# Transformer layer: ternary-weight self-attention, context cross-attention, low-rank expert feed-forward

A Trainium2 kernel in raw Bass, and a series of changes to it. Each change is traced through the code, then its result is given.

The kernel runs in two halves, and `second_half` loops over `g`, one pair of heads per step, for `GP = NB * NPAIR` = 128 attention steps. In a step the tensor engine makes scores in `ps_s[e]`, the vector engine's `maxima` writes masked scores into `prob[:, g % 2, e]` and their minima into `negmax[:, g % 2, e]`, and the scalar engine takes exponentials in place and rounds them to float16 in `halves`. GPSIMD's `low_probabilities` writes the rounding remainder beside them, and the sync engine transposes `halves[:, g % 2]` into `probT[:, g % 2]` for `weighted_sums`. `prob`, `halves` and `probT` each have two slots, picked by `g % 2`. Within a half, all order between engines comes from hand-counted semaphores, among them `max_done`, `exp_done`, `prob_hi`, `prob_lo`, `probT_in` and `o_ready`.

## The inputs

The reference program's inputs, by name, type and shape:

~~~text
x: float32 [16, 256, 1024]
ctx_2048: float32 [16, 256, 1024]
L0_attn_w_q: float32 [1024, 1024]
L0_attn_w_k: float32 [1024, 1024]
L0_attn_w_v: float32 [1024, 1024]
L0_attn_w_o: float32 [1024, 1024]
L0_ffn_A: float32 [8, 64, 1024]
L0_ffn_B: float32 [8, 1024, 64]
L0_ffn_Wr: float32 [8, 1024]
L0_ffn_br: float32 [8]
~~~

## The kernel

This version passes the check below. Parts that the changes do not touch are left out, as marked.

~~~python
from contextlib import ExitStack
import numpy as np
import concourse.bass as bass
from concourse import mybir
F32 = mybir.dt.float32
F16 = mybir.dt.float16
BF16 = mybir.dt.bfloat16
ALU = mybir.AluOpType
ACT = mybir.ActivationFunctionType
AX = mybir.AxisListType
P = 128
NB = 16
T = 256
NT = T // P
D = 1024
DT = D // P
H = 16
HD = D // H
NPAIR = H // 2
GROUP = 128
NG = D // GROUP
BANK = 512
NJ = 3
PVW = HD + 2
E = 8
R = 64
ER = E * R
ERT = ER // P
MASK = -1e30
NO_SCORE = 3e38
W_SCALE = 256.0
E_SCALE = 64.0
LN_EPS = 1e-5
SCALE_EPS = 1e-8
# ... lines 35 to 44 left out
IDENT_DONE = 4
def split_product(pe, out, lhs, rhs, n_tiles, part=None):
    for a in part or range(n_tiles):
        for k, (i, j) in enumerate(((0, 1), (1, 0), (0, 0))):
            last = pe.matmul(out, lhs(i, a), rhs(j, a), start=a == 0 and k == 0,
                             stop=a == n_tiles - 1 and k == 2)
    return last
# ... lines 52 to 63 left out
def masked_scores(dve, scores, least, bank, mask, scale, done):
    for n, cols, hidden in ((0, slice(0, P), mask[:, P:2 * P]), (1, slice(P, 3 * P), mask[:])):
        dve.tensor_tensor_reduce(scores[:, cols], bank[:, cols], hidden, scale, NO_SCORE,
                                 ALU.add, ALU.min, least[:, n:n + 1]).then_inc(done, 1)
def exponentials(act, prob, least):
    act.activation(prob[:, 0:P], prob[:, 0:P], ACT.Exp, scale=-1.0, bias=least[:, 0:1])
    return act.activation(prob[:, P:3 * P], prob[:, P:3 * P], ACT.Exp, scale=-1.0,
                          bias=least[:, 1:2])
# ... lines 72 to 79 left out
def program(nc, x, ctx, w_q, w_k, w_v, w_o, A, B, Wr, br, rope_cos, rope_sin, out):
    scratch = nc.dram_tensor("after_self_attention", (NB, T, D), F32, kind="Internal").ap()
    queries = nc.dram_tensor("queries", (NB, NT, P, 2 * D), F16, kind="Internal").ap()
    with ExitStack() as st:
        def sb(name, shape, dt=F32):
            return st.enter_context(nc.sbuf_tensor(name, shape, dt))
        ident = sb("ident", [P, P])
        mask = sb("mask", [P, 2 * P])
        ps_j = [st.enter_context(nc.psum_tensor(f"ps_j{k}", [P, BANK], F32)) for k in range(NJ)]
        ps_s = [st.enter_context(nc.psum_tensor(f"ps_s{k}", [P, BANK], F32)) for k in range(2)]
        ps_t = [st.enter_context(nc.psum_tensor(f"ps_t{k}", [P, BANK], F32)) for k in range(2)]
        ps_o = st.enter_context(nc.psum_tensor("ps_o", [P, BANK], F32))
# ... lines 92 to 97 left out
        yT_last = st.enter_context(nc.semaphore("yT_last"))
# ... lines 99 to 101 left out
def second_half_inputs(nc, st, name, between):
    def sb(what, shape, dt=F32):
        return st.enter_context(nc.sbuf_tensor(f"{what}_{name}", shape, dt))
# ... lines 105 to 109 left out
def self_attention(nc, consts, banks, mats, rope_cos, rope_sin, x, scratch, queries, A, B, Wr, br,
                   ctx, begun, yT_last):
    st = ExitStack()
    def sb(name, shape, dt=F32):
        return st.enter_context(nc.sbuf_tensor(name, shape, dt))
# ... lines 115 to 118 left out
    NBANK = len(ps_j)
# ... lines 120 to 141 left out
    NS = 4
# ... lines 143 to 147 left out
    def staging(name, slots, pairs):
        with ExitStack() as tmp:
            return [tmp.enter_context(nc.sbuf_tensor(f"{n}_{name}", shape, dt)) for n, shape, dt in
# ... lines 151 to 163 left out
    GP = NB * NPAIR
    SCORES, SUMS = 1, 2
# ... lines 166 to 178 left out
    GEND = GP + 4
# ... lines 180 to 186 left out
    NQKV = 3 * DT
    def tiles_at(g, k):
        return [number[c] for c in made[g][k:k + 1]] if g in made else []
# ... lines 190 to 195 left out
    NX = 2 * ERT + DT + 1
    experts = {GP: list(range(3)), GP + 1: list(range(3, 10)), GP + 2: list(range(10, NX + 4))}
    def experts_at(g):
        return [("w", 0, c) for c in experts.get(g, [])]
# ... lines 200 to 207 left out
    NM = NT * NB
# ... lines 209 to 225 left out
    def in_xin(c):
        return c[1] != 1 if c[0] == "x" else c[1] in (NM - 3, NM - 1)
    def tile(c):
        return xin[:] if in_xin(c) else xres[:].rearrange("p k i -> p (k i)")
    def before(c):
        users = [o for o in splits if in_xin(o) == in_xin(c)]
        return users[users.index(c) - 1 if c in users else -1]
    def bank(c):
        return ps_j[place[c] % NBANK]
    def ready(c):
        return place[c] + 1
    with st:
        def sem(name):
            return st.enter_context(nc.semaphore(name))
# ... lines 240 to 294 left out
        def freed(c):
            if c[0] == "qk":
                return raw_done, c[1] + 1
            k = place[c] % NBANK
            return j_free[k], len([o for o in order[k:place[c] + 1:NBANK] if o[0] != "qk"])
        def x_transposed(m):
            b = m // 2
            return xT_in[b % 2], 32 * (b // 2) + 16 * (m % 2) + 16
        def transposed(c):
            return x_transposed(c[1]) if c[0] == "x" else (q2T_in, 16 * (c[1] + 1))
        def sum_loaded(m):
            return res_in[m % 2], 16 * (m // 2 + 1)
        def sum_stored(m):
            return x1_out[m % 2], 16 * (m // 2 + 1)
        def weights_loaded(n):
            if n < NQKV:
                return w_in[n % NS], 16 * (n // NS + 1)
            return wo_in[n % 2], 16 * ((n - NQKV) // 2 + 1)
        def weights_transposed(n):
            return wT_in[n % 2], 16 * (n // 2 + 1)
        def half_transposed(n, i):
            return woT_in[i], 16 * (n - NQKV + 1)
# ... lines 317 to 325 left out
        def bank_of(c):
            to = halves_of(c)[0]
            n = to.shape[1] * to.shape[2]
            return bank(("w", 0, c))[:, 0:n].rearrange("p (a n) -> p a n", a=to.shape[1])
        def factor(c):
            return E_SCALE if c < NX else 1.0
        @block.sync
        def _(sp):
# ... lines 334 to 375 left out
            def load_x(m):
                sp.wait_ge(x_lo, split[before(("x", m))] + 1)
                sp.dma_start(xin[:], x_t[m]).then_inc(x_in, 16)
            def transpose_tile(c):
# ... lines 380 to 386 left out
                else:
                    if b > 1:
                        sp.wait_ge(j_ready, ready(("qk", NPAIR * (b - 1) - 1, 0)))
                    to = xT[:, b % 2, :, :, bass.ts(m % 2, P)].rearrange("p i a q -> p (i a) q")
                sp.dma_start_transpose(to, xh[:].rearrange("p i d -> p (i d)")) \
                    .then_inc(transposed(c)[0], 16)
            def store_queries(m):
                sp.wait_ge(*transposed(("q", m)))
                sp.dma_start(q_t[m], q2T[:].rearrange("p a q -> p (a q)")).then_inc(q_out, 16)
            def load_sum(m):
                sp.wait_ge(x_lo, split[before(("q", m))] + 1)
                sp.dma_start(tile(("q", m)), x_t[m]).then_inc(sum_loaded(m)[0], 16)
            def store_sum(m):
                for j in (0, 1):
                    sp.wait_ge(*freed(("o", m // 2, 2 * (m % 2) + j)))
                sp.dma_start(scr_t[m], tile(("q", m))).then_inc(sum_stored(m)[0], 16)
            def transpose_y(b):
                sp.wait_ge(y_lo, NPAIR * b + NPAIR)
                if b > 0:
                    sp.wait_ge(j_ready, ready(("o", b - 1, 3)))
                else:
                    for i in range(2):
# ... lines 409 to 423 left out
            def transpose_probabilities(g):
                sp.wait_ge(prob_lo, 2 * g + 2)
                if g > 0:
                    sp.wait_ge(o_ready, g)
                sp.dma_start_transpose(
                    probT[:].rearrange("p e i k q -> p (e i k) q"),
                    halves[:].rearrange("p e i n -> p (e i n)")).then_inc(probT_in, 16)
            for m in range(NT):
                sp.dma_start(tile(("x", m)), x_t[m]).then_inc(x_first[m], 16)
# ... lines 433 to 477 left out
        def _(pe):
            def claim(c):
                if place[c] >= NBANK:
                    pe.wait_ge(*freed(order[place[c] - NBANK]))
                return bank(c)
            def queries_and_keys(g):
# ... lines 484 to 492 left out
                split_product(pe, to[:, T:2 * T], lambda i, a: wkT[:, i, a, bass.ts(s, P)],
                              lambda i, a: xT[:, b % 2, i, a, :], DT).then_inc(j_ready, 1)
            def scores(g):
                pe.wait_ge(qk_done, g + 1)
# ... lines 497 to 500 left out
            def weighted_sums(g):
# ... lines 502 to 508 left out
                for e in range(2):
                    last = weights_times_values(pe, ps_o[:, e],
                                                lambda i, k: probT[:, e, i, k], v, 2 * t + e)
                last.then_inc(o_ready, 1)
            def product_of_values(c):
                b, j = c[1], c[2]
# ... lines 515 to 519 left out
                split_product(pe, to[:], lambda i, a: xT[:, b % 2, i, a, bass.ts(j // 2, P)],
                              lambda i, a: wvT[:, i, a, bass.ts(j % 2, BANK)], DT) \
                    .then_inc(j_ready, 1)
            def out_projection(c):
                b, j = c[1], c[2]
# ... lines 525 to 529 left out
                split_product(pe, to[:], lambda i, a: yT[:, i, a, bass.ts(j // 2, P)],
                              lambda i, a: woT[:, i, a, bass.ts(j % 2, BANK)], DT) \
                    .then_inc(j_ready, 1)
            def expert_transposes(c):
                to = claim(("w", 0, c))
# ... lines 535 to 552 left out
                else:
                    if c == NX:
                        pe.wait_ge(kv_in, 16)
                    for a in range(2):
                        for n in range(NT):
                            last = pe.transpose(to[:, bass.ts(a * NT + n, P)],
                                                kv[:, n, bass.ts(2 * (c - NX) + a, P)], ident[:])
                last.then_inc(j_ready, 1)
            pe.wait_ge(zeroed, 3)
            for g in range(GEND):
# ... lines 563 to 577 left out
        def _(act):
            def scaled_rows(n):
# ... lines 580 to 584 left out
                for i, scale in ((0, scaleW), (1, low)):
                    if n > NQKV:
                        act.wait_ge(*half_transposed(n - 1, i))
                    for g in range(NG):
                        cols = bass.ts(g, GROUP)
                        last = act.activation(rows[:, i, cols], sign[:, cols], ACT.Copy,
                                              scale=scale[:, n % NS, g:g + 1])
                    last.then_inc(halved, 1)
            def high_ahead(c):
                act.wait_ge(j_ready, ready(("w", 0, c)))
                act.activation(halves_of(c)[0], bank_of(c), ACT.Copy, scale=factor(c)) \
                    .then_inc(ahead_hi, 1)
# ... lines 597 to 602 left out
            def high_tile(c):
                act.wait_ge(ln_done, norm[c] + 1)
                if split[c] > 0:
                    act.wait_ge(*transposed(splits[split[c] - 1]))
                act.activation(xh[:, 0], tile(c), ACT.Copy).then_inc(x_hi, 1)
            def high_values(c):
                b, j = c[1], c[2]
                act.wait_ge(j_ready, ready(c))
                if b > 0:
                    act.wait_ge(o_ready, NPAIR * (b - 1) + 4 * (j % 2) + 4)
                act.activation(v[:, 0, j // 2, bass.ts(j % 2, H // 2), 0:HD],
                               bank(c)[:].rearrange("p (h d) -> p h d", d=HD),
                               ACT.Copy, scale=1.0 / W_SCALE).then_inc(v_hi, 1)
            def high_y(g):
                b, t = g // NPAIR, g % NPAIR
                act.wait_ge(y_done, g + 1)
                if t == 0 and b > 0:
                    act.wait_ge(yT_in, 32 * b)
                act.activation(yh[:, :, 0, bass.ts(t, P)], y[:, g % 2], ACT.Copy).then_inc(y_hi, 1)
            def projection(g):
                act.wait_ge(j_ready, ready(("qk", g, 0)))
                if g > 1:
                    act.wait_ge(qk_done, g - 1)
                act.activation(raw[:, g % 2].rearrange("p w n -> p (w n)"), bank(("qk", g, 0))[:],
                               ACT.Copy, scale=1.0 / W_SCALE).then_inc(raw_done, 1)
            def probabilities(g):
                for e in range(2):
                    act.wait_ge(max_done, 4 * g + 2 * e + 2)
                    exponentials(act, prob[:, e], negmax[:, e]).then_inc(exp_done, 1)
                    act.wait_ge(exp_done, 2 * g + e + 1)
                    if g > 0:
                        act.wait_ge(probT_in, 16 * g)
                    act.activation(halves[:, e, 0, :], prob[:, e], ACT.Copy) \
                        .then_inc(prob_hi, 1)
            for n in range(len(made[-1])):
                if n < NT:
# ... lines 639 to 662 left out
        def _(pool):
            def reciprocal_root(c):
                pool.wait_ge(ln_stat, 4 * norm[c] + 4)
                pool.tensor_tensor(rstd[:], rstd[:], minus_half[:], ALU.pow).then_inc(ln_pow, 1)
            def low_first_values(n):
                pool.wait_ge(first_hi, n + 1)
                if n == 0:
                    pool.memset(v2[:, 0, 0, :, :, HD:HD + 1], 1.0)
                    pool.memset(v2[:, 0, 1, :, :, HD:HD + 1], 0.0)
                pool.tensor_tensor(v2[:, 0, 1, n, :, 0:HD],
                                   kv[:, n].rearrange("p (h d) -> p h d", d=HD),
                                   v2[:, 0, 0, n, :, 0:HD], ALU.subtract)
            def low_tile(c):
                pool.wait_ge(x_hi, split[c] + 1)
                pool.tensor_tensor(xh[:, 1], tile(c), xh[:, 0], ALU.subtract).then_inc(x_lo, 1)
            def sines(g):
                pool.wait_ge(swapped[g % 2], 64 * (g // 2 + 1))
                pool.tensor_tensor(swp[:], swp[:],
                                   sin[:].unsqueeze(1).broadcast_to([P, 2, T]), ALU.mult) \
                    .then_inc(sin_done, 1)
            def low_y(g):
                pair = bass.ts(g % NPAIR, P)
                pool.wait_ge(y_hi, g + 1)
                pool.tensor_tensor(yh[:, :, 1, pair], y[:, g % 2], yh[:, :, 0, pair],
                                   ALU.subtract).then_inc(y_lo, 1)
            def low_probabilities(g):
                for e in range(2):
                    pool.wait_ge(prob_hi, 2 * g + e + 1)
                    pool.tensor_tensor(halves[:, e, 1, :], prob[:, e],
                                       halves[:, e, 0, :],
                                       ALU.subtract).then_inc(prob_lo, 1)
            make_identity(pool, ident, mask, consts_done)
            pool.memset(minus_half[:], -0.5).then_inc(zeroed, 1)
            pool.memset(v[:, 0, :, :, HD:HD + 1], 1.0).then_inc(zeroed, 1)
            pool.memset(v[:, 1, :, :, HD:HD + 1], 0.0).then_inc(zeroed, 1)
            pool.wait_ge(zeroed, 3)
            for c in norms[0:3]:
                reciprocal_root(c)
                if c in splits[0:2]:
                    low_tile(c)
            pool.wait_ge(tables_in, 32)
            for g in range(GEND):
                if 0 <= g - SCORES < GP:
                    sines(g - SCORES)
                if 0 <= g - SUMS - 1 < GP:
                    low_y(g - SUMS - 1)
                if g in stats_at:
                    reciprocal_root(stats_at[g])
                if 0 <= g - SCORES < GP:
                    low_probabilities(g - SCORES)
                if g in split_at:
                    low_tile(split_at[g])
                for n in range(NT) if g == GP + 1 else ():
                    low_first_values(n)
        @block.vector
        def _(dve):
            def ternary(n):
# ... lines 720 to 734 left out
                dve.tensor_tensor(low[:, u, :], scaleW[:, u, :], high[:, u, :],
                                  ALU.subtract).then_inc(low_done, 1)
                before = n - 2 if n < NQKV else n - 1
                for to, k, side in ((below, 1, ALU.is_lt), (sign, 0, ALU.is_gt)):
# ... lines 739 to 743 left out
                dve.wait_ge(compared, 2 * n + 2)
                dve.tensor_tensor(sign, sign, below, ALU.subtract).then_inc(signs, 1)
            def tile_stats(c):
                n, divisor = norm[c], HD ** 0.5 if c[0] == "q" else 1.0
# ... lines 748 to 762 left out
            def norm_apply(c):
# ... lines 764 to 766 left out
                dve.tensor_scalar(tile(c), tile(c), mv[:, 0:1], rstd[:],
                                  ALU.subtract, ALU.mult).then_inc(ln_done, 1)
            def low_values(c):
                b, j = c[1], c[2]
                heads = bass.ts(j % 2, H // 2)
                dve.wait_ge(v_hi, values.index(c) + 1)
                dve.scalar_tensor_tensor(
                    v[:, 1, j // 2, heads, 0:HD],
                    bank(c)[:].rearrange("p (h d) -> p h d", d=HD),
                    1.0 / W_SCALE, v[:, 0, j // 2, heads, 0:HD],
                    ALU.mult, ALU.subtract).then_inc(freed(c)[0], 1)
            def low_ahead(c):
                dve.wait_ge(ahead_hi, c + 1)
# ... lines 780 to 782 left out
            def add_projection(c):
                m = 2 * c[1] + c[2] // 2
                z = tile(("q", m))[:, bass.ts(c[2] % 2, BANK)]
                dve.wait_ge(j_ready, ready(c))
                dve.wait_ge(*sum_loaded(m))
                dve.scalar_tensor_tensor(z, bank(c)[:], 1.0 / W_SCALE, z, ALU.mult, ALU.add) \
                    .then_inc(freed(c)[0], 1)
            def maxima(g):
                for e in range(2):
                    dve.wait_ge(s_ready, 2 * g + e + 1)
                    if g > 0:
                        dve.wait_ge(prob_lo, 2 * g + e - 1)
                    masked_scores(dve, prob[:, e], negmax[:, e], ps_s[e], mask, -HD ** -0.5,
                                  max_done)
            def rotated(g):
# ... lines 798 to 808 left out
                dve.wait_ge(qk_hi, g + 1)
                dve.tensor_tensor(qk[:, 1], z, qk[:, 0], ALU.subtract).then_inc(qk_done, 1)
            def normalised(g):
                dve.wait_ge(o_ready, g + 1)
                dve.reciprocal(rinv[:], ps_o[:, :, :, HD]).then_inc(recip_done, 1)
                if g > 1:
                    dve.wait_ge(y_lo, g - 1)
                dve.wait_ge(recip_done, g + 1)
                dve.tensor_tensor(
                    y[:, g % 2].rearrange("p n (e d) -> p e n d", e=2),
                    ps_o[:, :, :, 0:HD], rinv[:].unsqueeze(3).broadcast_to([P, 2, NT, HD]),
                    ALU.mult).then_inc(y_done, 1)
# ... lines 821 to 857 left out
def second_half(nc, consts, banks, scratch, queries, ctx, begun, left, yT_last, out):
# ... lines 859 to 861 left out
    NBANK = len(ps_j)
# ... lines 863 to 865 left out
    def sb(name, shape, dt=F32):
        return st.enter_context(nc.sbuf_tensor(name, shape, dt))
    def sem(name):
        return st.enter_context(nc.semaphore(name))
# ... lines 870 to 873 left out
    GP = NB * NPAIR
    SUMS = 3
    FIRST, SECOND = range(DT // 2), range(DT // 2, DT)
    EXTRA = ((("h", 0, 2, SECOND),),
# ... lines 878 to 884 left out
    GEND = NPAIR * (NB + 2)
    HIGH_AHEAD = ((), (), (), (("t", 0, 2),), (("k", 2, -1), ("k", 3, -1)), (),
                  tuple(("x", k, 1) for k in range(4)), ())
    HIGH_BEHIND = ((), (), (), (("k", 0, -1), ("k", 1, -1)), (("t", 1, 2),), (), (), ())
    LAST = ((("h", 0, 2),),
            (),
            (("h", 1, 2),),
            (("t", 0, 2), ("k", 0, -1), ("k", 1, -1)),
            (("k", 2, -1), ("k", 3, -1), ("t", 1, 2), ("e", 0, 2)),
            (("e", 1, 2),),
            tuple(("x", k, 1) for k in range(4)) + (("e", 2, 2),),
            (("e", 3, 2), ("gate", 0, 1)))
    PARTS = 13
    woT, yT, sums = left
    out_parts = {g: [(u // DT, u % DT) for u in range(2 * NT * DT * (g - 1) // PARTS,
                                                      2 * NT * DT * g // PARTS)]
                 for g in range(1, PARTS + 1)}
    out_added = {max(g for g in out_parts if j in [c[0] for c in out_parts[g]]): j
                 for j in range(2 * NT)}
    def listed(table, g):
        return [(c[0], g // NPAIR - c[2], c[1]) + c[3:] for c in table[g % NPAIR]
                if 0 <= g // NPAIR - c[2] < NB]
    order = []
    for g in range(GEND):
        order += [("o", NB - 1, j) for j, a in out_parts.get(g, []) if a == 0]
        order += [c[0:3] for c in listed(EXTRA, g) if c[3] is not SECOND]
    place = {c: n for n, c in enumerate(order)}
    with st:
        aT, bT, kv, rT, bias, rank_of, kT, qT0, v = begun[0:9]
        qT1, x1, x2_0, hg = second_half_inputs(
            nc, st, "kept", (("qT1", [P, NT, 2 * D], F16), ("x1", [P, 2, NT, D]),
                             ("x2_0", [P, NT, D]), ("hg", [P, NT, ER])))[9:]
        qT = [qT0, qT1]
        q_stats = sb("q_stats", [P, NT, 2, 6])
        q_mv = sb("q_mv", [P, NT, 2])
        q_rstd = sb("q_rstd", [P, NT])
        x3 = sb("x3", [P, NT, D])
        prob = sb("prob2", [P, 2, 2, 3 * P])
        halves = sb("halves2", [P, 2, 2, 2, 3 * P], F16)
        probT = sb("probT2", [P, 2, 2, 2, 3, P], F16)
        negmax = sb("negmax2", [P, 2, 2, NT])
        rinv = sb("rinv2", [P, 2, NT])
        stats_x2 = sb("stats_x2", [P, NT, 2, 6])
        mv = sb("mv2", [P, NT, 2])
        rstd = sb("rstd2", [P, NT])
        nothing = sb("nothing2", [P, 1])
        minus_mean = sb("minus_mean", [P, NT])
        offset = sb("offset", [P, NT])
        minus_half = sb("minus_half2", [P, NT])
        logit = sb("logit", [P, NT, E])
        top = sb("top", [P, NT])
        gap = sb("gap", [P, NT, E])
        gexp = sb("gexp", [P, NT, E])
        rank = sb("rank", [P, NT, E])
        best = sb("best", [P, NT])
        total = sb("total", [P, NT])
        weight = sb("weight", [P, NT])
        onehot = sb("onehot", [P, NT, E])
        gate = sb("gate", [P, NT, E])
        x2_1 = sb("x2_1", [P, NT, D])
        sb("unused", [P, 2 * D])
        x3T = sb("x3T", [P, 2, DT, T], F16)
        x2 = [x2_0, x2_1, sb("x2_2", [P, NT, D])]
        hT = sb("hT", [P, 2, NT, ERT, P], F16)
        q_last = sb("q_last", [P, NT, D])
        qh_last = sb("qh_last", [P, NT, 2, D], F16)
        ctx_in, x1_in = sem("ctx_in"), sem("x1_in")
        sums_out = sem("sums_out")
        out_ready = sem("out_ready")
        q_last_in = sem("q_last_in")
        q_stat = sem("q_stat")
        q_pow = sem("q_pow")
        q_norm = sem("q_norm")
        q_hi = sem("q_hi")
        q_lo = sem("q_lo")
        qT_in = [sem(f"qT_in{k}") for k in range(2)]
        out_done = [sem(f"out_done{k}") for k in range(3)]
        j_ready = sem("j_ready2")
        j_free = [sem(f"j_free2_{k}") for k in range(NBANK)]
        hi_done = sem("hi_done2")
        v_hi = sem("v_hi2")
# ... lines 966 to 977 left out
        ln_pow = sem("ln_pow2")
        ln_done = sem("ln_done2")
        gate_done = sem("gate_done")
        gating = sem("gating")
        l_ready = sem("l_ready")
        l_read = sem("l_read")
        gap_exp = sem("gap_exp")
        zeroed = sem("zeroed2")
        block = st.enter_context(nc.Block())
        def bank(c):
            return ps_j[place[c] % NBANK]
        def ready(c):
            return len([o for o in order[:place[c] + 1] if o[0] != "o"])
        def freed(c):
            return j_free[place[c] % NBANK], place[c] // NBANK + 1
        def halves_done(c):
            return len([o for o in order[:place[c] + 1] if o[0] in "kxt"])
        def transposed(g):
            return probT_in[g % 2], 16 * (g // 2 + 1)
        @block.sync
        def _(sp):
            def transpose_probabilities(g):
                sp.wait_ge(prob_lo, g + 1)
                if g > 1:
                    sp.wait_ge(o_ready, g - 1)
                sp.dma_start_transpose(
                    probT[:, g % 2].rearrange("p e i k q -> p (e i k) q"),
                    halves[:, g % 2].rearrange("p e i n -> p (e i n)")) \
                    .then_inc(transposed(g)[0], 16)
            def store(f):
                for j in range(4):
                    sp.wait_ge(*freed(("e", f, j)))
                sp.dma_start(out_t[f], x2[f % 3][:]).then_inc(out_done[f % 3], 16)
            def transpose_last_queries(n):
                sp.wait_ge(q_lo, n + 1)
                sp.dma_start_transpose(qT[(NB - 1) % 2][:, n].rearrange("p (a q) -> p a q", q=P),
                                       qh_last[:, n].rearrange("p i d -> p (i d)")) \
                    .then_inc(q_last_in, 16)
            def store_sum(n):
                for j in (2 * n, 2 * n + 1):
                    sp.wait_ge(*freed(("o", NB - 1, j)))
                sp.dma_start(x_t[NB - 1][:, n], sums[n]).then_inc(sums_out, 16)
            sp.dma_start(kv[:], ctx_t[1]).then_inc(ctx_in, 16)
            sp.dma_start(x1[:, 0], x_t[0]).then_inc(x1_in, 16)
            for g in range(GP):
                b, s = g // NPAIR, g % NPAIR
                if s == 1 and 0 < b < NB - 1:
                    sp.wait_ge(j_ready, ready(("k", b, 3)))
                    sp.wait_ge(v_done, 2 * b)
                    sp.dma_start(kv[:], ctx_t[b + 1]).then_inc(ctx_in, 16)
                if s == 0 and b >= 3:
                    store(b - 3)
                if g - 1 in out_added and out_added[g - 1] % 2:
                    store_sum(out_added[g - 1] // 2)
                if s == 2 and b + 2 < NB:
                    if b > 0:
                        sp.wait_ge(s_ready, H * b)
                    sp.dma_start(qT[(b + 1) % 2][:], q_t[b + 1]).then_inc(qT_in[(b + 1) % 2], 16)
                if s == 4 and b + 1 < NB:
                    if b > 0:
                        sp.wait_ge(x2_done, NPAIR * b)
                    if b == NB - 2:
                        sp.wait_ge(sums_out, 16 * NT)
                    sp.dma_start(x1[:, (b + 1) % 2], x_t[b + 1]).then_inc(x1_in, 16)
                if b == NB - 2 and s >= NPAIR - NT:
                    transpose_last_queries(s - (NPAIR - NT))
                transpose_probabilities(g)
            for f in range(NB - 3, NB):
                store(f)
            for k in range(3):
                sp.wait_ge(out_done[k], 16 * len(range(k, NB, 3)))
        @block.tensor
        def _(pe):
            def claim(c):
                if place[c] >= NBANK:
                    pe.wait_ge(*freed(order[place[c] - NBANK]))
                return bank(c)
            def transposes(src, c):
                to = claim(c)
                for a in range(2):
                    for n in range(NT):
                        last = pe.transpose(to[:, bass.ts(a * NT + n, P)],
                                            src[:, n, bass.ts(2 * c[2] + a, P)], ident[:])
                last.then_inc(j_ready, 1)
            def scores(g):
                b, t = g // NPAIR, g % NPAIR
# ... lines 1064 to 1075 left out
            def weighted_sums(g):
# ... lines 1077 to 1082 left out
                for e in range(2):
                    last = weights_times_values(pe, ps_o[:, e],
                                                lambda i, k: probT[:, g % 2, e, i, k],
                                                v[:, b % 2], 2 * t + e)
                last.then_inc(o_ready, 1)
            def logits(f):
                pe.wait_ge(*freed(("x", f, 3)))
                pe.wait_ge(y_done, min(NPAIR * (f + 2) - 1 - SUMS, GP))
                for n in range(NT):
                    last = split_product(pe, ps_l[:, n],
                                         lambda i, a: x3T[:, i, a, bass.ts(n, P)],
                                         lambda i, a: rT[:, i, a, :], DT)
                last.then_inc(l_ready, 1)
            def hidden(f, n, part):
                to = claim(("h", f, n)) if part is FIRST else bank(("h", f, n))
                last = split_product(pe, to[:], lambda i, a: x3T[:, i, a, bass.ts(n, P)],
                                     lambda i, a: aT[:, i, a, :], DT, part)
                if part is SECOND:
                    last.then_inc(j_ready, 1)
            def hidden_transposes(f, n):
                to = claim(("t", f, n))
                pe.wait_ge(*freed(("h", f, n)))
                for a in range(ERT):
                    last = pe.transpose(to[:, bass.ts(a, P)], hg[:, n, bass.ts(a, P)], ident[:])
                last.then_inc(j_ready, 1)
            def expert_out(f, j):
                n, half = j // 2, j % 2
                to = claim(("e", f, j))
                pe.wait_ge(*freed(("t", f, n)))
                split_product(pe, to[:], lambda i, a: hT[:, i, n, a, :],
                              lambda i, a: bT[:, i, a, bass.ts(half, BANK)], ERT) \
                    .then_inc(j_ready, 1)
            def out_projection(j, a):
                to = claim(("o", NB - 1, j)) if a == 0 else bank(("o", NB - 1, j))
                if (j, a) == (0, 0):
                    pe.wait_ge(yT_last, 16 * NT)
                last = split_product(pe, to[:], lambda i, a: yT[:, i, a, bass.ts(j // 2, P)],
                                     lambda i, a: woT[:, i, a, bass.ts(j % 2, BANK)], DT, (a,))
                if a == DT - 1:
                    last.then_inc(out_ready, 1)
            pe.wait_ge(zeroed, 3 + E)
            for g in range(GEND):
                if g < GP:
                    scores(g)
                if g % NPAIR == NPAIR - 1 and 0 <= g // NPAIR - 1 < NB:
                    logits(g // NPAIR - 1)
                if 0 <= g - SUMS < GP:
                    weighted_sums(g - SUMS)
                for j, a in out_parts.get(g, []):
                    out_projection(j, a)
                for kind, b, k, part in listed(EXTRA, g):
                    if kind == "k":
# ... lines 1135 to 1146 left out
        def _(act):
            def high(dst, c):
                act.wait_ge(j_ready, ready(c))
                act.activation(dst, bank(c)[:], ACT.Copy).then_inc(hi_done, 1)
            def pair(k):
                return slice(2 * k, 2 * k + 2)
# ... lines 1153 to 1158 left out
            def values(b, n):
# ... lines 1160 to 1162 left out
                act.activation(v[:, b % 2, 0, n, :, 0:HD],
                               kv[:, n].rearrange("p (h d) -> p h d", d=HD),
                               ACT.Copy).then_inc(v_hi, 1)
            def norm_apply(f, a):
                act.wait_ge(ln_pow, 2 * f + 2)
                if f > 0:
                    act.wait_ge(j_ready, ready(("x", f - 1, 3)))
                act.activation(x3[:, a, :], x2[f % 3][:, a, :], ACT.Identity,
                               scale=rstd[:, a:a + 1], bias=offset[:, a:a + 1]) \
                    .then_inc(ln_done, 1)
            def gate_exp(f):
                act.wait_ge(gating, 7 * f + 2)
                act.activation(gexp[:], gap[:], ACT.Exp).then_inc(gap_exp, 1)
            def probabilities(g):
                for e in range(2):
                    act.wait_ge(max_done, 4 * g + 2 * e + 2)
                    exponentials(act, prob[:, g % 2, e], negmax[:, g % 2, e]) \
                        .then_inc(exp_done, 1)
                act.wait_ge(exp_done, 2 * g + 2)
                if g > 1:
                    act.wait_ge(*transposed(g - 2))
                act.activation(halves[:, g % 2, :, 0, :], prob[:, g % 2], ACT.Copy) \
                    .then_inc(prob_hi, 1)
            def high_last_queries(n):
                act.wait_ge(q_norm, n + 1)
                act.activation(qh_last[:, n, 0], q_last[:, n], ACT.Copy).then_inc(q_hi, 1)
            for g in range(GEND):
                r, s = g // NPAIR, g % NPAIR
                if s == 5 and 0 <= r - 1 < NB:
                    norm_apply(r - 1, 1)
                for c in listed(HIGH_AHEAD, g):
                    high(high_of(c), c)
                if g < GP:
                    probabilities(g)
                for c in listed(HIGH_BEHIND, g):
# ... lines 1198 to 1209 left out
        def _(pool):
            def reciprocal_root(n):
                pool.wait_ge(ln_stat, 8 * n + 8)
                pool.tensor_tensor(rstd[:], rstd[:], minus_half[:], ALU.pow) \
                    .then_inc(ln_pow, 1)
                pool.wait_ge(ln_pow, 2 * n + 1)
                pool.tensor_tensor(offset[:], minus_mean[:], rstd[:], ALU.mult) \
                    .then_inc(ln_pow, 1)
            def values(b, n):
                pool.wait_ge(v_hi, 2 * b + n - 1)
                pool.tensor_tensor(v[:, b % 2, 1, n, :, 0:HD],
                                   kv[:, n].rearrange("p (h d) -> p h d", d=HD),
                                   v[:, b % 2, 0, n, :, 0:HD], ALU.subtract) \
                    .then_inc(v_done, 1)
            def residual(g):
                b, t = g // NPAIR, g % NPAIR
                if t == 0:
                    pool.wait_ge(x1_in, 16 * (b + 1))
                pool.wait_ge(y_done, g + 1)
                pair = bass.ts(t, P)
                pool.tensor_tensor(x2[b % 3][:, :, pair], x2[b % 3][:, :, pair],
                                   x1[:, b % 2, :, pair], ALU.add).then_inc(x2_done, 1)
            def low_probabilities(g):
                pool.wait_ge(prob_hi, g + 1)
                pool.tensor_tensor(halves[:, g % 2, :, 1, :], prob[:, g % 2],
                                   halves[:, g % 2, :, 0, :], ALU.subtract).then_inc(prob_lo, 1)
            pool.memset(minus_half[:], -0.5).then_inc(zeroed, 1)
            pool.memset(v[:, 1, 0, :, :, HD:HD + 1], 1.0).then_inc(zeroed, 1)
            pool.memset(v[:, 1, 1, :, :, HD:HD + 1], 0.0).then_inc(zeroed, 1)
            for e in range(E):
                pool.memset(rank_of[:, e:e + 1], float(E - e)).then_inc(zeroed, 1)
            pool.wait_ge(zeroed, 3 + E)
            def last_root():
                pool.wait_ge(q_stat, 3 * NT + 1)
                pool.tensor_tensor(q_rstd[:], q_rstd[:], minus_half[:], ALU.pow) \
                    .then_inc(q_pow, 1)
            def low_last_queries(n):
                pool.wait_ge(q_hi, n + 1)
                pool.tensor_tensor(qh_last[:, n, 1], q_last[:, n], qh_last[:, n, 0],
                                   ALU.subtract).then_inc(q_lo, 1)
            for g in range(GEND):
                r, s = g // NPAIR, g % NPAIR
                if s == 4 and 0 <= r - 1 < NB:
                    reciprocal_root(r - 1)
                if r == NB - 2 and s == NPAIR - NT:
                    last_root()
                if 0 <= g - SUMS < GP:
                    residual(g - SUMS)
                if g < GP:
                    low_probabilities(g)
                if r == NB - 2 and s >= NPAIR - NT:
                    low_last_queries(s - (NPAIR - NT))
                if s == 7 and r + 1 < NB:
                    values(r + 1, 0)
                if s == 0 and 1 <= r < NB:
                    values(r, 1)
        @block.vector
        def _(dve):
            def half_stats(f, j):
                for a in range(NT):
                    dve.bn_stats(stats_x2[:, a, j, :], x2[f % 3][:, a, bass.ts(j, BANK)]) \
                        .then_inc(ln_stat, 1)
# ... lines 1272 to 1283 left out
            def low(dst, hi, c):
                dve.wait_ge(hi_done, halves_done(c))
                src = bank(c)[:].rearrange("p (a n) -> p a n", a=hi.shape[1])
                dve.tensor_tensor(dst, src, hi, ALU.subtract).then_inc(freed(c)[0], 1)
            def low_pair(to, c):
                a = slice(2 * c[2], 2 * c[2] + 2)
                low(to[:, 1, a, :], to[:, 0, a, :], c)
            def add_expert_out(f, j):
                c = ("e", f, j)
                z = x2[f % 3][:, j // 2, bass.ts(j % 2, BANK)]
                dve.wait_ge(j_ready, ready(c))
                dve.scalar_tensor_tensor(z, bank(c)[:], 1.0 / (E_SCALE * R), z,
                                         ALU.mult, ALU.add).then_inc(freed(c)[0], 1)
# ... lines 1297 to 1304 left out
            def gate_first(f):
# ... lines 1306 to 1308 left out
                dve.tensor_tensor(gap[:], logit[:], top[:].unsqueeze(2).broadcast_to([P, NT, E]),
                                  ALU.subtract).then_inc(gating, 1)
                dve.wait_ge(gating, 7 * f + 2)
                dve.scalar_tensor_tensor(rank[:], gap[:], 0.0,
# ... lines 1313 to 1327 left out
            def gated(f, n):
                c = ("h", f, n)
                dve.wait_ge(j_ready, ready(c))
                if n == 0:
                    dve.wait_ge(gate_done, f + 1)
                dve.tensor_tensor(hg[:, n].rearrange("p (e r) -> p e r", e=E),
                                  bank(c)[:].rearrange("p (e r) -> p e r", e=E),
                                  gate[:, n].unsqueeze(2).broadcast_to([P, E, R]),
                                  ALU.mult).then_inc(freed(c)[0], 1)
            def maxima(g):
                for e in range(2):
                    dve.wait_ge(s_ready, 2 * g + e + 1)
                    if g > 1:
                        dve.wait_ge(prob_lo, g - 1)
                    masked_scores(dve, prob[:, g % 2, e], negmax[:, g % 2, e], ps_s[e], mask,
                                  -1.0, max_done)
            def normalised(g):
                b, t = g // NPAIR, g % NPAIR
                dve.wait_ge(o_ready, g + 1)
                dve.reciprocal(rinv[:], ps_o[:, :, :, HD]).then_inc(recip_done, 1)
                if t == 0 and b > 2:
                    dve.wait_ge(out_done[b % 3], 16 * (b // 3))
                dve.wait_ge(recip_done, g + 1)
                dve.tensor_tensor(
                    x2[b % 3][:, :, bass.ts(t, P)].rearrange("p n (e d) -> p e n d", e=2),
                    ps_o[:, :, :, 0:HD],
                    rinv[:].unsqueeze(3).broadcast_to([P, 2, NT, HD]),
                    ALU.mult).then_inc(y_done, 1)
# ... lines 1356 to 1363 left out
                for n in range(NT):
                    dve.bn_aggr(q_mv[:, n, :], q_stats[:, n]).then_inc(q_stat, 1)
                dve.wait_ge(q_stat, 3 * NT)
                dve.tensor_scalar(q_rstd[:], q_mv[:, :, 1], LN_EPS, float(HD), ALU.add,
                                  ALU.mult).then_inc(q_stat, 1)
            def last_queries(n):
                dve.wait_ge(q_pow, 1)
                dve.tensor_scalar(q_last[:, n], x1[:, (NB - 1) % 2, n], q_mv[:, n, 0:1],
                                  q_rstd[:, n:n + 1], ALU.subtract, ALU.mult).then_inc(q_norm, 1)
            def add_projection(j):
                c = ("o", NB - 1, j)
                z = sums[j // 2][:, bass.ts(j % 2, BANK)]
                dve.wait_ge(out_ready, j + 1)
                dve.scalar_tensor_tensor(z, bank(c)[:], 1.0 / W_SCALE, z, ALU.mult, ALU.add) \
                    .then_inc(freed(c)[0], 1)
            dve.wait_ge(zeroed, 3 + E)
            for g in range(GEND):
                r, s = g // NPAIR, g % NPAIR
                if g < GP:
                    maxima(g)
                if r == NB - 2 and s >= NPAIR - NT:
                    last_queries(s - (NPAIR - NT))
                if s == 7 and 0 <= r - 1 < NB:
                    biased_logits(r - 1)
                if 0 <= g - SUMS < GP:
# ... lines 1389 to 1415 left out
def rope_tables():
# ... lines 1417 to 1420 left out
    cos = np.tile(np.cos(angle), (4, 1))
    sin = np.concatenate([-np.sin(angle), np.sin(angle)] * 2)
    return cos.astype(np.float32), sin.astype(np.float32)
INPUTS = ("x", "ctx_2048", "L0_attn_w_q", "L0_attn_w_k", "L0_attn_w_v", "L0_attn_w_o",
          "L0_ffn_A", "L0_ffn_B", "L0_ffn_Wr", "L0_ffn_br")
def kernel(**inputs):
# ... lines 1427 to 1432 left out
    aps = [nc.dram_tensor(name, a.shape, F32, kind="ExternalInput").ap()
           for name, a in arrays.items()]
    out = nc.dram_tensor("out", (NB, T, D), F32, kind="ExternalOutput").ap()
# ... lines 1436 to 1439 left out
~~~

## The check

Each version is built for the chip and then run in the instruction-level simulator with its race detector on. The run must end, and the outputs must be finite and agree with the reference within bounds. A version can fail by a data race (a PSUM bank conflict among them), a semaphore race, a deadlock, NaN or inf, wrong values, a read of memory that it has not written, or a refusal by the build. The simulator fills memory that was never written with NaN and refuses most reads of bytes that still belong to an earlier tile.

## Change 1, to the kernel above

~~~diff
--- before.py
+++ after.py
@@ -997,7 +997,7 @@
         @block.sync
         def _(sp):
             def transpose_probabilities(g):
-                sp.wait_ge(prob_lo, g + 1)
+                sp.wait_ge(prob_lo, 2 * g + 2)
                 if g > 1:
                     sp.wait_ge(o_ready, g - 1)
                 sp.dma_start_transpose(
@@ -1178,11 +1178,11 @@
                     act.wait_ge(max_done, 4 * g + 2 * e + 2)
                     exponentials(act, prob[:, g % 2, e], negmax[:, g % 2, e]) \
                         .then_inc(exp_done, 1)
-                act.wait_ge(exp_done, 2 * g + 2)
-                if g > 1:
-                    act.wait_ge(*transposed(g - 2))
-                act.activation(halves[:, g % 2, :, 0, :], prob[:, g % 2], ACT.Copy) \
-                    .then_inc(prob_hi, 1)
+                    act.wait_ge(exp_done, 2 * g + e + 1)
+                    if g > 1:
+                        act.wait_ge(*transposed(g - 2))
+                    act.activation(halves[:, g % 2, e, 0, :], prob[:, g % 2, e], ACT.Copy) \
+                        .then_inc(prob_hi, 1)
             def high_last_queries(n):
                 act.wait_ge(q_norm, n + 1)
                 act.activation(qh_last[:, n, 0], q_last[:, n], ACT.Copy).then_inc(q_hi, 1)
@@ -1230,9 +1230,11 @@
                 pool.tensor_tensor(x2[b % 3][:, :, pair], x2[b % 3][:, :, pair],
                                    x1[:, b % 2, :, pair], ALU.add).then_inc(x2_done, 1)
             def low_probabilities(g):
-                pool.wait_ge(prob_hi, g + 1)
-                pool.tensor_tensor(halves[:, g % 2, :, 1, :], prob[:, g % 2],
-                                   halves[:, g % 2, :, 0, :], ALU.subtract).then_inc(prob_lo, 1)
+                for e in range(2):
+                    pool.wait_ge(prob_hi, 2 * g + e + 1)
+                    pool.tensor_tensor(halves[:, g % 2, e, 1, :], prob[:, g % 2, e],
+                                       halves[:, g % 2, e, 0, :],
+                                       ALU.subtract).then_inc(prob_lo, 1)
             pool.memset(minus_half[:], -0.5).then_inc(zeroed, 1)
             pool.memset(v[:, 1, 0, :, :, HD:HD + 1], 1.0).then_inc(zeroed, 1)
             pool.memset(v[:, 1, 1, :, :, HD:HD + 1], 0.0).then_inc(zeroed, 1)
~~~

The change splits the second half's `probabilities` and `low_probabilities` into one instruction per `e`, and makes `transpose_probabilities` wait for `prob_lo` at `2 * g + 2`. Two things are to be checked: whether the `prob_lo` wait in `maxima` covers the last read of `prob[:, g % 2, e]` from two steps before, and whether the wait in `transpose_probabilities` covers both `e` slices of `halves`.

`low_probabilities` now issues two subtractions per `g`, each with `.then_inc(prob_lo, 1)`. Step 0 therefore takes `prob_lo` to 1 after `e = 0` and to 2 after `e = 1`. `maxima` still says `dve.wait_ge(prob_lo, g - 1)`, the same number for either `e`. At `g = 2` the number is 1. For `e = 0` the increment that makes 1 is the read of `prob[:, 0, 0]`, so that write is ordered. For `e = 1`, `masked_scores` writes `prob[:, 0, 1]`, and its last reader is the subtraction that makes the count 2. A count of 1 releases the vector engine while that GPSIMD read may still be open.

`transpose_probabilities` waits for `2 * g + 2`. Steps 0 to `g` hold exactly 2(g + 1) increments, so both subtractions of step `g` are complete. Each of them waited for `prob_hi` at `2 * g + e + 1`, so both rounded slices of `halves` are written too. This place holds. The overwrite of `prob[:, 0, 1]` at `g = 2` is a data race.

Verdict: it fails with a data race.

Result: the version failed with a data race.

~~~text
RaceCondition: Single-core race (core 0)
WRITE(prob2) without proper synchronization with prior op READ(prob2) which is Pool instruction #665, but this WRITE is only synchronized with Pool instructions through #664.
Prior Instruction I-35394 :  PL TensorTensor wait:S[prob_hi2]>=2 out=[dt.float16@halves2_set+1152:[[3072, 128], [1, 384]]] in=[dt.float32@prob2_set+384:[[1536, 128], [1, 384]], dt.float16@halves2_set+768:[[3072, 128], [1, 384]]] op=AluOpType.subtract  update:S[prob_lo2]++1
[cut]
~~~

## Change 2, to the kernel above

~~~diff
--- before.py
+++ after.py
@@ -1338,7 +1338,7 @@
                 for e in range(2):
                     dve.wait_ge(s_ready, 2 * g + e + 1)
                     if g > 1:
-                        dve.wait_ge(prob_lo, g - 1)
+                        dve.wait_ge(prob_lo, 2 * g + e - 3)
                     masked_scores(dve, prob[:, g % 2, e], negmax[:, g % 2, e], ps_s[e], mask,
                                   -1.0, max_done)
             def normalised(g):
~~~

The change replaces the `prob_lo` threshold `g - 1` in the second half's `maxima` with `2 * g + e - 3`. Two things are to be checked: whether the increments `low_probabilities` has made by then can bring `prob_lo` to that threshold for every `g` and `e`, and whether the threshold covers the last read of `prob[:, g % 2, e]` before `masked_scores` overwrites it.

`low_probabilities` is still one instruction per `g`, so `prob_lo` stands at `g + 1` once step `g` is done. The new thresholds are 1 and 2 at `g = 2`, which steps 0 and 1 supply, and 3 at `g = 3`, `e = 0`, which step 2 supplies. At `g = 3`, `e = 1` the threshold is 2 * 3 + 1 - 3 = 4, and the fourth increment is that of `low_probabilities(3)`.

That instruction waits for `prob_hi` at 4, which `probabilities(3)` makes after waiting for `max_done` at 4 * 3 + 2 * 1 + 2 = 16. Steps 0 to 2 of `maxima` give 12 and `e = 0` of step 3 gives 2 more, so the count is 14. The last two come from `masked_scores` at `g = 3`, `e = 1`, which stands behind the wait for `prob_lo` at 4. The circle is closed with `prob_lo` at 3.

The last read of `prob[:, g % 2, e]` is counted at `g - 1`, and `2 * g + e - 3` is never below that for `g > 1`. Coverage holds; the vector engine simply never gets past its wait.

Verdict: it deadlocks.

Result: the version deadlocked.

~~~text
DeadlockException: Deadlock detected!
simulate(): machine quiescent with 51 timeline(s) still parked — deadlock:
  core 0 I-24950: parked on SemWait { wait: SyncWait { sync_type: semaphore, id: 201, ant_name: Some("prob_lo2"), wait_mode: sem_ge_imm, wait_value: Some(4), wait_reg: None }, receive_overhead_ns: 0 }
  core 0 I-25631: parked on DeviceAcquire { device: Engine { engine: PE, component: WAIT_STAGE }, role: OTHER, parts: DeviceParts { mask: 65535, mode: 0 } }
  core 0 I-25631: parked on SemWait { wait: SyncWait { sync_type: semaphore, id: 198, ant_name: Some("max_done2"), wait_mode: sem_ge_imm, wait_value: Some(16), wait_reg: None }, receive_overhead_ns: 29 }
  core 0 I-25632: parked on DeviceAcquire { device: Engine { engine: PE, component: WAIT_STAGE }, role: OTHER, parts: DeviceParts { mask: 65535, mode: 0 } }
[cut]
~~~

## Change 3, to the kernel above

~~~diff
--- before.py
+++ after.py
@@ -1178,11 +1178,11 @@
                     act.wait_ge(max_done, 4 * g + 2 * e + 2)
                     exponentials(act, prob[:, g % 2, e], negmax[:, g % 2, e]) \
                         .then_inc(exp_done, 1)
-                act.wait_ge(exp_done, 2 * g + 2)
-                if g > 1:
-                    act.wait_ge(*transposed(g - 2))
-                act.activation(halves[:, g % 2, :, 0, :], prob[:, g % 2], ACT.Copy) \
-                    .then_inc(prob_hi, 1)
+                    act.wait_ge(exp_done, 2 * g + e + 1)
+                    if g > 1:
+                        act.wait_ge(*transposed(g - 2))
+                    act.activation(halves[:, g % 2, e, 0, :], prob[:, g % 2, e], ACT.Copy) \
+                        .then_inc(prob_hi, 1)
             def high_last_queries(n):
                 act.wait_ge(q_norm, n + 1)
                 act.activation(qh_last[:, n, 0], q_last[:, n], ACT.Copy).then_inc(q_hi, 1)
@@ -1230,9 +1230,11 @@
                 pool.tensor_tensor(x2[b % 3][:, :, pair], x2[b % 3][:, :, pair],
                                    x1[:, b % 2, :, pair], ALU.add).then_inc(x2_done, 1)
             def low_probabilities(g):
-                pool.wait_ge(prob_hi, g + 1)
-                pool.tensor_tensor(halves[:, g % 2, :, 1, :], prob[:, g % 2],
-                                   halves[:, g % 2, :, 0, :], ALU.subtract).then_inc(prob_lo, 1)
+                for e in range(2):
+                    pool.wait_ge(prob_hi, 2 * g + e + 1)
+                    pool.tensor_tensor(halves[:, g % 2, e, 1, :], prob[:, g % 2, e],
+                                       halves[:, g % 2, e, 0, :],
+                                       ALU.subtract).then_inc(prob_lo, 1)
             pool.memset(minus_half[:], -0.5).then_inc(zeroed, 1)
             pool.memset(v[:, 1, 0, :, :, HD:HD + 1], 1.0).then_inc(zeroed, 1)
             pool.memset(v[:, 1, 1, :, :, HD:HD + 1], 0.0).then_inc(zeroed, 1)
~~~

The change splits the second half's `probabilities` and `low_probabilities` into one instruction per `e`, leaving the `prob_lo` waits in `transpose_probabilities` and `maxima` as they are. Two things are to be checked: whether the `prob_lo` wait in `maxima` covers the last read of `prob[:, g % 2, e]` before its overwrite, and whether the wait in `transpose_probabilities` covers every write of `halves[:, g % 2]`.

Each step now adds 2 to `prob_lo`, one per `e`. `maxima` waits for `g - 1`: at `g = 2` that is 1, which only the `e = 0` subtraction of step 0 has to supply. `masked_scores` for `e = 1` then overwrites `prob[:, 0, 1]`, whose reader makes the count 2. This wait is one short, and it is a fault.

`transpose_probabilities(0)` waits for `prob_lo` at `g + 1` = 1, and its `o_ready` wait applies only for `g > 1`. The count is 1 once the `e = 0` subtraction is done. The DMA then reads `halves[:, 0]` whole, 2 * 2 * 384 = 1536 columns per partition. The scalar engine writes `halves[:, 0, 1, 0, :]` after its second pair of exponentials, and GPSIMD writes `halves[:, 0, 1, 1, :]` after that. Neither write is counted in the 1.

Both faults open at the same count. The transpose of step 0 needs nothing more, while `e = 1` at `g = 2` stands behind two reductions of `e = 0`, so the race on `halves` is likely met first; either one is a data race.

Verdict: it fails with a data race.

Result: the version failed with a data race.

~~~text
RaceCondition: Single-core race (core 0)
READ(halves2) without proper synchronization with prior op WRITE(halves2) which is Activation instruction #1691, but this READ is only synchronized with Activation instructions through #1688. The current op is SDMA packets on HWDGE queue of SP (qSPDynamicHW) engines 0,1,2,3,4,5,6,7,8,9,10,11,12,13,14,15 (#950 on engine 0).
Prior Instruction I-33324 : ACT Activation wait:S[exp_done2]>=2 out=[dt.float16@halves2_set+768:[[3072, 128], [1, 384]]] in=[dt.float32@prob2_set+384:[[1536, 128], [1, 384]], 0, 1, 0] func=ActivationFunctionType.Copy  update:S[prob_hi2]++1
Current Instruction I-24942 :  SP DmaTransposeAnt wait:S[prob_lo2]>=1 out=[dt.float16@probT2_set:[[3072, 128], [128, 12], [1, 128]]] in=[dt.float16@halves2_set:[[3072, 128], [1, 1536]]] tile_src_rows=16 tile_src_cols=128  update:S[probT_in2_0]+=16
~~~

## Change 4, to the kernel above

~~~diff
--- before.py
+++ after.py
@@ -997,7 +997,7 @@
         @block.sync
         def _(sp):
             def transpose_probabilities(g):
-                sp.wait_ge(prob_lo, g + 1)
+                sp.wait_ge(prob_lo, 2 * g + 2)
                 if g > 1:
                     sp.wait_ge(o_ready, g - 1)
                 sp.dma_start_transpose(
@@ -1178,11 +1178,11 @@
                     act.wait_ge(max_done, 4 * g + 2 * e + 2)
                     exponentials(act, prob[:, g % 2, e], negmax[:, g % 2, e]) \
                         .then_inc(exp_done, 1)
-                act.wait_ge(exp_done, 2 * g + 2)
-                if g > 1:
-                    act.wait_ge(*transposed(g - 2))
-                act.activation(halves[:, g % 2, :, 0, :], prob[:, g % 2], ACT.Copy) \
-                    .then_inc(prob_hi, 1)
+                    act.wait_ge(exp_done, 2 * g + e + 1)
+                    if g > 1:
+                        act.wait_ge(*transposed(g - 2))
+                    act.activation(halves[:, g % 2, e, 0, :], prob[:, g % 2, e], ACT.Copy) \
+                        .then_inc(prob_hi, 1)
             def high_last_queries(n):
                 act.wait_ge(q_norm, n + 1)
                 act.activation(qh_last[:, n, 0], q_last[:, n], ACT.Copy).then_inc(q_hi, 1)
@@ -1230,9 +1230,11 @@
                 pool.tensor_tensor(x2[b % 3][:, :, pair], x2[b % 3][:, :, pair],
                                    x1[:, b % 2, :, pair], ALU.add).then_inc(x2_done, 1)
             def low_probabilities(g):
-                pool.wait_ge(prob_hi, g + 1)
-                pool.tensor_tensor(halves[:, g % 2, :, 1, :], prob[:, g % 2],
-                                   halves[:, g % 2, :, 0, :], ALU.subtract).then_inc(prob_lo, 1)
+                for e in range(2):
+                    pool.wait_ge(prob_hi, 2 * g + e + 1)
+                    pool.tensor_tensor(halves[:, g % 2, e, 1, :], prob[:, g % 2, e],
+                                       halves[:, g % 2, e, 0, :],
+                                       ALU.subtract).then_inc(prob_lo, 1)
             pool.memset(minus_half[:], -0.5).then_inc(zeroed, 1)
             pool.memset(v[:, 1, 0, :, :, HD:HD + 1], 1.0).then_inc(zeroed, 1)
             pool.memset(v[:, 1, 1, :, :, HD:HD + 1], 0.0).then_inc(zeroed, 1)
@@ -1338,7 +1340,7 @@
                 for e in range(2):
                     dve.wait_ge(s_ready, 2 * g + e + 1)
                     if g > 1:
-                        dve.wait_ge(prob_lo, g - 1)
+                        dve.wait_ge(prob_lo, 2 * g + e - 3)
                     masked_scores(dve, prob[:, g % 2, e], negmax[:, g % 2, e], ps_s[e], mask,
                                   -1.0, max_done)
             def normalised(g):
~~~

The change splits the second half's `probabilities` and `low_probabilities` into one instruction per `e` and rewrites the `prob_lo` thresholds in `transpose_probabilities` and `maxima`. Two things are to be checked: whether `prob_lo` at `2 * g + e - 3` covers the last read of `prob[:, g % 2, e]` before `masked_scores` overwrites it, and whether `prob_lo` at `2 * g + 2` covers every write of `halves[:, g % 2]`.

`low_probabilities` makes two increments per step, so the subtraction for step `g - 2` and slice `e` is number 2(g - 2) + e + 1 = `2 * g + e - 3`. At `g = 2` these are 1 and 2, at `g = 3` they are 3 and 4. That subtraction is the last reader of `prob[:, g % 2, e]`, and it waited for `prob_hi` at its own number, so the scalar engine's copy from the slice is complete as well. The GPSIMD cores each take instructions in order, so a later one cannot supply the count. The scores it works on come from `maxima(g - 2)`, already past on the vector engine, and the old wait at `g - 1` already stood for the subtraction of step `g - 2`, so the wait closes no new circle.

`halves[:, g % 2]` has four written slices in step `g`: two copies counted on `prob_hi` and two subtractions counted on `prob_lo`. Each subtraction waits for its copy, and `2 * g + 2` is every `prob_lo` increment of steps 0 to `g`. All four are therefore written before the transpose. The next copies into the slot wait for `transposed(g - 2)` inside the `e` loop, and the subtractions follow them through `prob_hi`.

Verdict: it passes the check.

Result: the version passed the check.
